# Delaying the FFN work two GRU steps behind the recurrence, with a third hidden-state buffer and a denser early schedule for the x projections

A Trainium2 kernel in raw Bass, reviewed for correctness before it was run.

## The reference

~~~python
import numpy as np
import jax
import jax.numpy as jnp
def _softmax(x, axis=-1):
    return jax.nn.softmax(x, axis=axis)
def _gelu(x):
    return jax.nn.gelu(x, approximate=True)
def _silu(x):
    return jax.nn.silu(x)
def _sigmoid(x):
    return jax.nn.sigmoid(x)
def _layernorm(x, axis=-1, eps=1e-05):
    m = jnp.mean(x, axis=axis, keepdims=True)
    v = jnp.var(x, axis=axis, keepdims=True)
    return (x - m) / jnp.sqrt(v + eps)
def _scatter_add(tgt, idx, src, axis=0):
    return tgt.at[idx].add(src)
def _segment_sum(src, seg, n):
    return jax.ops.segment_sum(src, seg, n)
kernel_name = 'mk_adaln_ffn_d1_seqx_r8_ed85ca'
def setup_inputs(seed: int=0):
    np.random.seed(seed)
    _w = jnp.asarray
    def _rec_inputs():
        import jax
        import jax.numpy as jnp
        _rk = jax.random.key(seed)
        x = -1.394e-06 + 0.9999 * jax.random.normal(jax.random.fold_in(_rk, 1), (32, 32, 256), jnp.float32)
        _lenS = 32 - jax.random.randint(jax.random.fold_in(_rk, 7), (32,), 0, max(1, 32 // 4) + 1, jnp.int32)
        _lenS2 = 32 - jax.random.randint(jax.random.fold_in(_rk, 8), (32,), 0, max(1, 32 // 4) + 1, jnp.int32)
        cond_2048 = -0.00499425 + 1.0058 * jax.random.normal(jax.random.fold_in(_rk, 11), (32, 256), jnp.float32)
        return (x, cond_2048)
    x, cond_2048 = _rec_inputs()
    def _L0_cond_setup():
        import jax, jax.numpy as jnp
        import numpy as np
        B, T, D = (16, 128, 256)
        key = jax.random.key(seed)
        k0, k1, k2, k3 = jax.random.split(key, 4)
        scale = 1.0 / np.sqrt(D)
        return {'initial_state': jax.random.normal(k0, (B, D), jnp.float32), 'inputs': jax.random.normal(k1, (B, T, D), jnp.float32), 'W_ih': jax.random.normal(k2, (D, 3 * D), jnp.float32) * scale, 'W_hh': jax.random.normal(k3, (D, 3 * D), jnp.float32) * scale, 'b_ih': jnp.zeros((3 * D,), jnp.float32), 'b_hh': jnp.zeros((3 * D,), jnp.float32)}
    _L0_cond_all = _L0_cond_setup()
    _L0_cond_in = {k: v for k, v in _L0_cond_all.items() if k in ('W_ih', 'W_hh', 'b_ih', 'b_hh')}
    del _L0_cond_all
    def _L0_ffn_setup():
        import jax, jax.numpy as jnp
        import numpy as np
        H = 256
        I = 128
        K = 8
        E = 128
        TOPK = 4
        EPS = 1e-08
        key = jax.random.key(seed)
        ks = jax.random.split(key, 10)
        s = 0.02
        return {'x': jax.random.normal(ks[0], (4, 256, H), jnp.float32), 'w_router': jax.random.normal(ks[1], (H, E), jnp.float32) * s, 'w_gate': jax.random.normal(ks[2], (H, K * I), jnp.float32) * s, 'w_up': jax.random.normal(ks[3], (H, K * I), jnp.float32) * s, 'w_down': jax.random.normal(ks[4], (I, H), jnp.float32) * s, 'amplitudes': jax.random.normal(ks[5], (E, K, 2), jnp.float32) * 0.1, 'expert_scale': jnp.ones((E,), jnp.float32), 'shared_w_gate': jax.random.normal(ks[6], (H, 2 * I), jnp.float32) * s, 'shared_w_up': jax.random.normal(ks[7], (H, 2 * I), jnp.float32) * s, 'shared_w_down': jax.random.normal(ks[8], (2 * I, H), jnp.float32) * s}
    _L0_ffn_all = _L0_ffn_setup()
    _L0_ffn_in = {k: v for k, v in _L0_ffn_all.items() if k in ('w_router', 'w_gate', 'w_up', 'w_down', 'amplitudes', 'expert_scale', 'shared_w_gate', 'shared_w_up', 'shared_w_down')}
    del _L0_ffn_all
    return {'x': x, 'cond_2048': cond_2048, 'L0_cond_W_ih': _L0_cond_in['W_ih'], 'L0_cond_W_hh': _L0_cond_in['W_hh'], 'L0_cond_b_ih': _L0_cond_in['b_ih'], 'L0_cond_b_hh': _L0_cond_in['b_hh'], 'L0_ffn_w_router': _L0_ffn_in['w_router'], 'L0_ffn_w_gate': _L0_ffn_in['w_gate'], 'L0_ffn_w_up': _L0_ffn_in['w_up'], 'L0_ffn_w_down': _L0_ffn_in['w_down'], 'L0_ffn_amplitudes': _L0_ffn_in['amplitudes'], 'L0_ffn_expert_scale': _L0_ffn_in['expert_scale'], 'L0_ffn_shared_w_gate': _L0_ffn_in['shared_w_gate'], 'L0_ffn_shared_w_up': _L0_ffn_in['shared_w_up'], 'L0_ffn_shared_w_down': _L0_ffn_in['shared_w_down']}
def reference(x, cond_2048, L0_cond_W_ih, L0_cond_W_hh, L0_cond_b_ih, L0_cond_b_hh, L0_ffn_w_router, L0_ffn_w_gate, L0_ffn_w_up, L0_ffn_w_down, L0_ffn_amplitudes, L0_ffn_expert_scale, L0_ffn_shared_w_gate, L0_ffn_shared_w_up, L0_ffn_shared_w_down):
    import jax
    import jax.numpy as jnp
    def _L0_cond_ref(initial_state, inputs, W_ih, W_hh, b_ih, b_hh):
        import jax, jax.numpy as jnp
        import numpy as np
        B, T, D = (16, 128, 256)
        def cell(h, x):
            gi = x @ W_ih + b_ih
            gh = h @ W_hh + b_hh
            i_r, i_z, i_n = jnp.split(gi, 3, axis=-1)
            h_r, h_z, h_n = jnp.split(gh, 3, axis=-1)
            r = jax.nn.sigmoid(i_r + h_r)
            z = jax.nn.sigmoid(i_z + h_z)
            n = jnp.tanh(i_n + r * h_n)
            h_new = (1.0 - z) * n + z * h
            return (h_new, h_new)
        xs = jnp.swapaxes(inputs, 0, 1)
        _, hs = jax.lax.scan(cell, initial_state, xs)
        return jnp.swapaxes(hs, 0, 1)
    def _L0_ffn_ref(x, w_router, w_gate, w_up, w_down, amplitudes, expert_scale, shared_w_gate, shared_w_up, shared_w_down):
        import jax, jax.numpy as jnp
        import numpy as np
        H = 256
        I = 128
        K = 8
        E = 128
        TOPK = 4
        EPS = 1e-08
        B, S, _ = x.shape
        T = B * S
        xt = x.reshape(T, H)
        probs = jax.nn.softmax(xt @ w_router, axis=-1)
        topk_p, topk_idx = jax.lax.top_k(probs, TOPK)
        topk_w = topk_p / (jnp.sum(topk_p, axis=-1, keepdims=True) + EPS)
        gate = (xt @ w_gate).reshape(T, K, I)
        up = (xt @ w_up).reshape(T, K, I)
        basis = jax.nn.silu(gate) * up
        p = amplitudes[..., 0] ** 2 + amplitudes[..., 1] ** 2
        mix = p / (jnp.sum(p, axis=-1, keepdims=True) + EPS)
        mix_sel = mix[topk_idx]
        mixed = jnp.einsum('tek,tki->tei', mix_sel, basis)
        down = jnp.einsum('tei,ih->teh', mixed, w_down)
        coeff = topk_w * expert_scale[topk_idx]
        out = jnp.einsum('teh,te->th', down, coeff)
        shared = jax.nn.silu(xt @ shared_w_gate) * (xt @ shared_w_up) @ shared_w_down
        out = out + shared
        return out.reshape(B, S, H)
    x = x + _L0_ffn_ref(_L0_cond_ref(cond_2048, x, L0_cond_W_ih, L0_cond_W_hh, L0_cond_b_ih, L0_cond_b_hh), L0_ffn_w_router, L0_ffn_w_gate, L0_ffn_w_up, L0_ffn_w_down, L0_ffn_amplitudes, L0_ffn_expert_scale, L0_ffn_shared_w_gate, L0_ffn_shared_w_up, L0_ffn_shared_w_down)
    return x
_drawn_inputs = setup_inputs
def setup_inputs(seed=0):
    import zlib
    import numpy as np
    out = dict(_drawn_inputs(seed))
    spreads = {'L0_cond_b_ih': (0.0, 0.8), 'L0_cond_b_hh': (0.0, 0.8), 'L0_ffn_expert_scale': (1.0, 0.6)}
    factors = {'cond_2048': 8.0,
     'L0_cond_W_ih': 8.0,
     'L0_cond_W_hh': 8.0,
     'L0_ffn_w_router': 8.0,
     'L0_ffn_w_gate': 8.0,
     'L0_ffn_w_up': 8.0,
     'L0_ffn_w_down': 8.0,
     'L0_ffn_amplitudes': 8.0,
     'L0_ffn_shared_w_gate': 8.0,
     'L0_ffn_shared_w_up': 8.0,
     'L0_ffn_shared_w_down': 8.0}
    for name, (base, spread) in spreads.items():
        noise = np.random.default_rng([zlib.crc32(name.encode()), seed]).standard_normal(out[name].shape)
        drawn = base * np.exp(spread * noise) if base else spread * noise
        out[name] = jnp.asarray(drawn.astype(out[name].dtype))
    for name, factor in factors.items():
        out[name] = (out[name] * factor).astype(out[name].dtype)
    return out
~~~

## The kernel before

This version passed the check below.

Parts that the change does not touch are left out, as marked.

~~~python
from contextlib import ExitStack
import concourse.bass as bass
from concourse import mybir
F32 = mybir.dt.float32
F32R = mybir.dt.float32r
BF16 = mybir.dt.bfloat16
ALU = mybir.AluOpType
ACT = mybir.ActivationFunctionType
B, T, D = 32, 32, 256
P = 128
Q = 32
NJ = P // Q
FJ = D // NJ
KB = D // P
TC = P // B
NC = T // TC
E, K, I = 128, 8, 128
TOPK, EPS = 4, 1e-8
UW = 256
NU = K * I // UW + 1
NB = 3
LOWEST, HIGHEST = -3.0e38, 3.0e38
HN, R, Z, IN = 0, FJ, 2 * FJ, 3 * FJ
WARM = 13
EARLY = [4, 5, 6, 7, 8, 9, 12, 13, 10, 14]
EARLY_PAIRS = [[0], [1], [2], [3, 4]]
TURN_PAIR = {1: 2, 5: 4, 7: 6}
KEEP_PAIR = {1: 2, 6: 4, 8: 6}
HI_AT = [(0, 1), (1, 2), (2, 4), (4, 6), (6, 8), (8, 9), (9, 10)]
LO_VECTOR_AT = [[], [1], [3], [5], [], [7], []]
LO_POOL_AT = [[0], [], [2], [4], [6], [8], [9]]
NE = len(EARLY)
def build(nc, x, cond, w_ih, w_hh, b_ih, b_hh, w_router, w_gate, w_up, w_down, amplitudes, expert_scale,
          sw_gate, sw_up, sw_down, out):
    with ExitStack() as ctx:
        def sb(name, shape, dt=F32):
            return ctx.enter_context(nc.sbuf_tensor(name, shape, dt))
        def bank(name):
            return ctx.enter_context(nc.psum_tensor(name, [P, 512], F32))
        def sem(name):
            return ctx.enter_context(nc.semaphore(name))
        whh = sb("whh", [P, KB, 3 * D])
        wih = sb("wih", [P, KB, 3 * D])
        wraw = sb("wraw", [P, KB, 2, UW * NU])
        whi = sb("whi", [P, KB, 2, UW * NU], F32R)
        wlo = sb("wlo", [P, KB, 2, UW * NU], F32R)
        rraw = sb("rraw", [P, KB, E])
# ... lines 48 to 54 left out
        bias = sb("bias", [P, 4 * FJ])
        early = sb("early", [P, NE, 4 * FJ])
        empty = sb("empty", [P, 2 * P], BF16)
        pick4 = sb("pick4", [NJ, NJ, Q])
        ident = sb("ident", [P, P])
        amp = sb("amp", [P, K, 2])
        amp2 = sb("amp2", [P, K, 2])
        pk = sb("pk", [P, K])
        psum_k = sb("psum_k", [P, 1])
        prec = sb("prec", [P, 1])
        scale_e = sb("scale_e", [P, 1])
        mix = sb("mix", [P, K])
        xT = sb("xT", [P, NC, KB, TC * B])
        xtok = sb("xtok", [P, NC, D])
        h0 = sb("h0", [P, FJ])
        hT0 = sb("hT0", [P, FJ])
        hT = sb("hT", [P, 2, KB, TC, B])
        hThi = sb("hThi", [P, 2, KB, TC, B], F32R)
        hTlo = sb("hTlo", [P, 2, KB, TC, B], F32R)
        hhalf = sb("hhalf", [P, FJ])
        trz = sb("trz", [P, 2 * FJ])
        m = sb("m", [P, FJ])
        pre = sb("pre", [P, FJ])
        sc_mul = sb("sc_mul", [P, FJ, 2])
        sc_add = sb("sc_add", [P, FJ, 2])
        sc_out = sb("sc_out", [P, FJ, 2])
        th = sb("th", [P, 2, UW])
        p1 = sb("p1", [P, 2, UW])
        q = sb("q", [P, 2, K * I])
        shared = sb("shared", [P, 2, 2 * I])
        lx = sb("lx", [P, E + TOPK])
        v8 = sb("v8", [P, 8])
        keys = sb("keys", [P, 8])
        negmax = sb("negmax", [P, 1])
        ex = sb("ex", [P, E])
        exsum = sb("exsum", [P, 1])
# ... lines 91 to 95 left out
        emT = sb("emT", [P, P])
        coef = sb("coef", [P, 2, K])
        qc = sb("qc", [P, K * I])
        half = sb("half", [P, 4 * I])
        quarter = sb("quarter", [P, 2 * I])
        mixed = sb("mixed", [P, I])
        dhi = sb("dhi", [P, 2, 3, P], F32R)
        dlo = sb("dlo", [P, 2, 3, P], F32R)
        ot = sb("ot", [P, 2, D])
        gates = [bank("gates0"), bank("gates1")]
        unit_bank = [bank(f"unit{n}") for n in range(NB)]
        route = bank("route")
        turned = bank("turned")
        down = bank("down")
        LOGITS, EMT, COEF = slice(0, 2 * E), slice(2 * E, 3 * E), slice(3 * E, 3 * E + K)
        last_turned, last_down = gates[1], gates[0]
        early_bank = unit_bank + [turned, down]
        pair_bank = {2: route, 4: turned, 6: down}
        scaled_up = qc[:, 0:2 * UW].rearrange("p (n c) -> p n c", n=2)
        ld_bias = sem("ld_bias")
        ld_wih = [sem(f"ld_wih{s}") for s in range(KB)]
        ld_whh = [sem(f"ld_whh{s}") for s in range(KB)]
        ld_h0 = sem("ld_h0")
        ld_xfirst = sem("ld_xfirst")
        ld_xrest = sem("ld_xrest")
        ld_mix = sem("ld_mix")
        ld_routed = [sem(f"ld_routed{pair}") for pair in range(2)]
        ld_shared = sem("ld_shared")
        ld_router = sem("ld_router")
        ld_down = sem("ld_down")
        zeroed = sem("zeroed")
        const_ready = sem("const_ready")
        omz_ready = sem("omz_ready")
        empty_ready = sem("empty_ready")
        lx_ready = sem("lx_ready")
# ... lines 131 to 153 left out
        hhalf_ready = sem("hhalf_ready")
        hThi_ready = sem("hThi_ready")
        hTlo_ready = sem("hTlo_ready")
        logits_ready = sem("logits_ready")
        unit_ready = sem("unit_ready")
        th_ready = sem("th_ready")
        p1_ready = sem("p1_ready")
# ... lines 161 to 176 left out
        TOPK_STEPS = 7
        MIX_STEPS = 5
        PIECES = [(u, s) for u in range(NU) for s in range(KB)]
        LO_VECTOR = sum(LO_VECTOR_AT, [])
        LO_POOL = sum(LO_POOL_AT, [])
        LAST = NC - 1
# ... lines 183 to 198 left out
        def _(sp):
# ... lines 200 to 205 left out
            for pair in range(2):
                cols = slice(2 * UW * pair, 2 * UW * (pair + 1))
                for a, w in enumerate((w_gate, w_up)):
                    sp.dma_start(wraw[:, :, a, cols], w.rearrange("(p s) n -> p s n", s=KB)[:, :, cols])\
                        .then_inc(ld_routed[pair], 16)
                if pair == 0:
# ... lines 212 to 224 left out
                store(p)
            for parity in range(2):
                sp.wait_ge(stored[parity], 16 * (NC // 2))
        @block.gpsimd
        def _(pool):
            pool.wait_ge(zeroed, 2)
            pool.affine_select(out=pick4[:, :, :], in_=pick4[:, :, :], compare_op=ALU.not_equal, fill=1.0,
                               base=0, pattern=[[-1, NJ], [0, Q]], channel_multiplier=1).then_inc(const_ready, 1)
            pool.affine_select(out=ident[:, :], in_=ident[:, :], compare_op=ALU.not_equal, fill=1.0,
                               base=0, pattern=[[-1, P]], channel_multiplier=1).then_inc(const_ready, 1)
            pool.wait_ge(bias_ready, 1)
            pool.tensor_copy(early[:, :, HN:HN + FJ],
                             bias[:, HN:HN + FJ].rearrange("p (o c) -> p o c", o=1).to_broadcast([P, NE, FJ]))\
                .then_inc(early_hn, 1)
            def halves(t):
                c, k = t // TC, t % TC
                pool.wait_ge(hT_ready, t + 2)
                if k == 0 and c >= 2:
                    pool.wait_ge(unit_ready, NU * (c - 1))
                pool.tensor_copy(hThi[:, c % 2, :, k, :], hT[:, c % 2, :, k, :]).then_inc(hThi_ready, 1)
                pool.wait_ge(hThi_ready, t + 1)
                pool.tensor_tensor(hTlo[:, c % 2, :, k, :], hT[:, c % 2, :, k, :],
                                   hThi[:, c % 2, :, k, :].bitcast(F32), ALU.subtract).then_inc(hTlo_ready, 1)
            def scale_basis(p, part):
                if part == 0:
                    pool.wait_ge(coef_ready, p + 1)
                pool.wait_ge(q_ready, NU * p + 2 * (part + 1))
                ks, cols = slice(K // 2 * part, K // 2 * (part + 1)), slice(K // 2 * I * part, K // 2 * I * (part + 1))
                pool.tensor_tensor(qc[:, cols].rearrange("p (k i) -> p k i", i=I),
                                   q[:, p % 2, cols].rearrange("p (k i) -> p k i", i=I),
                                   coef[:, p % 2, ks].rearrange("p (k o) -> p k o", o=1).to_broadcast([P, K // 2, I]),
                                   ALU.mult).then_inc(pool_mix, 1)
            def add_basis(p):
                pool.wait_ge(pool_mix, MIX_STEPS * p + 2)
                pool.tensor_tensor(half[:, :], qc[:, 0:4 * I], qc[:, 4 * I:8 * I], ALU.add).then_inc(pool_mix, 1)
                pool.wait_ge(pool_mix, MIX_STEPS * p + 3)
                pool.tensor_tensor(quarter[:, :], half[:, 0:2 * I], half[:, 2 * I:4 * I], ALU.add)\
                    .then_inc(pool_mix, 1)
                pool.wait_ge(pool_mix, MIX_STEPS * p + 4)
                if p >= 1:
                    pool.wait_ge(turned_ready, p)
                pool.tensor_tensor(mixed[:, :], quarter[:, 0:I], quarter[:, I:2 * I], ALU.add)\
                    .then_inc(pool_mix, 1)
            def lo_piece(i):
                u, s = PIECES[i]
                cols = slice(UW * u, UW * (u + 1))
                pool.wait_ge(w_hi, i + 2)
                pool.tensor_tensor(wlo[:, s, :, cols], wraw[:, s, :, cols], whi[:, s, :, cols].bitcast(F32),
                                   ALU.subtract).then_inc(w_lo_pool, 1)
            def lo_down():
                pool.wait_ge(w_hi, len(PIECES) + 2)
                pool.tensor_tensor(dlo_w[:, :, :], draw[:, :, :], dhi_w[:, :, :].bitcast(F32), ALU.subtract)\
                    .then_inc(w_lo_pool, 1)
            for c in range(NC):
                for k in range(TC):
                    t = TC * c + k
                    halves(t)
                    if t < len(LO_POOL_AT):
                        for i in LO_POOL_AT[t]:
                            lo_piece(i)
                    if k == 3 and c >= 1:
                        scale_basis(c - 1, 0)
                    if k == 0 and c >= 2:
                        scale_basis(c - 2, 1)
                        add_basis(c - 2)
                    if (c, k) == (2, 1):
                        lo_down()
            scale_basis(LAST - 1, 1)
            add_basis(LAST - 1)
            scaled = q[:, LAST % 2, :]
            pool.wait_ge(q_ready, NU * LAST + 3)
            pool.tensor_tensor(half[:, 0:2 * I], scaled[:, 0:2 * I], scaled[:, 2 * I:4 * I], ALU.add)\
                .then_inc(tail_mix, 1)
            pool.wait_ge(tail_mix, 1)
            pool.wait_ge(q_ready, NU * LAST + 4)
            pool.tensor_tensor(quarter[:, :], half[:, 0:2 * I], scaled[:, 4 * I:6 * I], ALU.add).then_inc(tail_mix, 1)
        @block.scalar
        def _(act):
            for name, dst in ((b_ih, bi4), (b_hh, bh4)):
                act.dma_start(dst[:, :, :], name.rearrange("(g j c) -> j g c", g=3, j=NJ)).then_inc(ld_bias, 16)
            act.dma_start(h0[:, :], cond.rearrange("b (j c) -> j b c", j=NJ)).then_inc(ld_h0, 16)
            load_x(act, 0, 2, ld_xfirst)
            def keep_bias():
                act.wait_ge(bias_raised, 1)
                act.activation(bias[:, :], down[:, 0:4 * FJ], ACT.Copy).then_inc(bias_ready, 1)
            def load_gates(t):
                if t == 2:
                    act.wait_ge(bias_ready, 1)
                if t == EARLY[0]:
                    act.wait_ge(early_hn, 1)
                if t in EARLY:
                    act.wait_ge(early_ready, EARLY.index(t) // 2 + 1)
                act.activation(gates[t % 2][:, 0:4 * FJ], early[:, EARLY.index(t), :] if t in EARLY else bias[:, :],
                               ACT.Copy).then_inc(gates_loaded, 1)
            def keep_x_pair(c):
                act.wait_ge(x_raised, c + 2)
                act.activation(xT[:, c:c + 2, :, :].rearrange("p c s n -> p (c s n)"), pair_bank[c][:, 0:4 * P],
                               ACT.Copy)\
                    .then_inc(x_pair_turned, 1)
# ... lines 324 to 335 left out
            def hi_pieces(first, end):
                for u, s in PIECES[first:end]:
                    cols = slice(UW * u, UW * (u + 1))
                    act.wait_ge(ld_routed[u // 2] if u < NU - 1 else ld_shared, 16 * 2)
                    act.activation(whi[:, s, :, cols], wraw[:, s, :, cols], ACT.Copy).then_inc(w_hi, 1)
            def hi_down():
                act.wait_ge(ld_down, 32)
                act.activation(dhi_w[:, :, :], draw[:, :, :], ACT.Copy).then_inc(w_hi, 1)
            def tanh_gate(n):
                act.wait_ge(unit_ready, n + 1)
                if n >= 2:
                    act.wait_ge(p1_ready, n - 1)
# ... lines 348 to 353 left out
            def copy_emT(p):
                act.wait_ge(emT_turned, p + 1)
                act.activation(emT[:, :], route[:, EMT], ACT.Copy).then_inc(emT_ready, 1)
            def scale_up(u):
                n = NU * LAST + 1 + u
                act.wait_ge(unit_ready, n + 1)
                if u == 0:
                    act.wait_ge(coef_ready, NC)
                    act.wait_ge(pool_mix, MIX_STEPS * (LAST - 1) + 3)
                if u >= 2:
                    act.wait_ge(q_ready, n - 1)
                for k in range(2):
                    last = act.activation(scaled_up[:, u % 2, I * k:I * (k + 1)],
                                          unit_bank[n % NB][:, UW + I * k:UW + I * (k + 1)], ACT.Copy,
                                          scale=coef[:, LAST % 2, 2 * u + k:2 * u + k + 1])
                last.then_inc(up_scaled, 1)
            def hi_turned(p, source, parts, step):
                act.wait_ge(turned_ready, step)
                if p >= 2:
                    act.wait_ge(down_ready, p - 1)
                act.activation(dhi[:, p % 2, parts, :], source[:, 0:3 * P].rearrange("p (a b) -> p a b", a=3)[:, parts],
                               ACT.Copy).then_inc(dhi_ready, 1)
            def slot(c, k):
                p, t = c - 1, TC * c + k
                if t + 2 < T:
                    load_gates(t + 2)
                if t == 0:
                    hi_router()
                if t in KEEP_PAIR:
                    keep_x_pair(KEEP_PAIR[t])
                if t < len(HI_AT):
                    hi_pieces(*HI_AT[t])
                if p < 0:
                    return
                if k == 0:
                    if p >= 1:
                        tanh_gate(NU * p - 1)
                elif k == 1:
                    softmax_exp(p)
                    tanh_gate(NU * p)
                elif k == 2:
                    tanh_gate(NU * p + 1)
                    copy_emT(p)
                    if p >= 1:
                        hi_turned(p - 1, turned, slice(0, 3), p)
                elif k == 3:
                    tanh_gate(NU * p + 2)
                    tanh_gate(NU * p + 3)
                    if p == 0:
                        hi_down()
            keep_bias()
            for c in range(NC):
                for k in range(TC):
                    t = TC * c + k
                    tanh_rz(t)
                    tanh_n(t)
                    slot(c, k)
            tanh_gate(NU * LAST - 1)
            softmax_exp(LAST)
            tanh_gate(NU * LAST)
            copy_emT(LAST)
            for u in range(NU - 1):
                scale_up(u)
                tanh_gate(NU * LAST + 1 + u)
                if u == 0:
                    hi_turned(LAST, last_turned, slice(1, 3), LAST)
                if u == 1:
                    hi_turned(LAST - 1, turned, slice(0, 3), LAST + 1)
            hi_turned(LAST, last_turned, slice(0, 1), LAST + 2)
        @block.tensor
        def _(pe):
            def spread_bias(dst):
                for j in range(NJ):
                    last = pe.matmul(dst[Q * j:Q * (j + 1), 0:4 * FJ], pick4[:, j, :], bsum[:, :],
                                     start=True, stop=True, skip_group_check=True)
                return last
            def turn_x(c, dst, half):
                pe.wait_ge(ld_xfirst if c < 2 else ld_xrest, 16 * TC)
                for s in range(KB):
                    last = pe.transpose(dst[:, 2 * P * half + P * s:2 * P * half + P * (s + 1)],
                                        xtok[:, c, :].rearrange("p (f s) -> p s f", s=KB)[:, s, :], ident[:, :])
                last.then_inc(x_raised, 1)
            def wait_x(t):
                if t // TC < 2:
# ... lines 438 to 440 left out
            def x_part(t):
                g = gates[t % 2]
                if t < 2 or t % TC == 0 or t - 1 in EARLY:
                    wait_x(t)
                if t >= 2:
# ... lines 446 to 453 left out
            def early_x_pair(n):
                dst = early_bank[n % len(early_bank)]
                if n == 0:
                    pe.wait_ge(bias_ready, 1)
                if n >= len(early_bank):
                    pe.wait_ge(early_ready, n - len(early_bank) + 1)
                for a, t in enumerate(EARLY[2 * n:2 * n + 2]):
                    wait_x(t)
                    for s in range(KB):
                        for j in range(NJ):
                            last = pe.matmul(dst[Q * j:Q * (j + 1), 4 * FJ * a + R:4 * FJ * (a + 1)], x_block(t, s),
                                             wih[:, s, :].rearrange("p (g j c) -> p j g c", g=3, j=NJ)[:, j],
                                             start=(s == 0), stop=(s == KB - 1), skip_group_check=True)
                last.then_inc(early_raised, 1)
            def turn_x_pair(c):
                if c > 2:
                    pe.wait_ge(x_pair_turned, c // 2 - 1)
                else:
                    pe.wait_ge(x_turned, 2)
                turn_x(c, pair_bank[c], 0)
                turn_x(c + 1, pair_bank[c], 1)
            def h_part(t):
                pe.wait_ge(hT_ready, t + 1)
                if t in EARLY:
                    pe.wait_ge(gates_loaded, t - 1)
                g = gates[t % 2]
                for s in range(KB):
                    if t == 0:
                        pe.wait_ge(ld_whh[s], 32)
                    for j in range(NJ):
                        st = hT0[:, B * s:B * (s + 1)] if t == 0 else hT[:, (t - 1) // TC % 2, s, (t - 1) % TC, :]
                        last = pe.matmul(g[Q * j:Q * (j + 1), HN:HN + 3 * FJ], st,
                                         whh[:, s, :].rearrange("p (g j c) -> p j g c", g=3, j=NJ)[:, j],
                                         start=False, stop=(s == KB - 1), skip_group_check=True)
                last.then_inc(gates_ready, 1)
            def three(dst, p, cols, blocks):
                for s in blocks:
                    for n, (st, w) in enumerate(((hThi, whi), (hThi, wlo), (hTlo, whi))):
                        last = pe.matmul(dst, st[:, p % 2, s, :, :].rearrange("p t b -> p (t b)"), w[:, s, :, cols],
                                         start=(s == 0 and n == 0), stop=(s == KB - 1 and n == 2))
                return last
            def logits(p):
                pe.wait_ge(hThi_ready, TC * (p + 1))
                if p == 0:
                    pe.wait_ge(w_lo, 1)
                else:
                    pe.wait_ge(coef_ready, p)
                for s in range(KB):
                    pe.matmul(route[:, LOGITS], hThi[:, p % 2, s, :, :].rearrange("p t b -> p (t b)"),
                              wrouter[:, s, :, :].rearrange("p a e -> p (a e)"),
                              start=(s == 0), stop=False, skip_group_check=True)
                pe.wait_ge(hTlo_ready, TC * (p + 1))
                for s in range(KB):
                    last = pe.matmul(route[:, 0:E], hTlo[:, p % 2, s, :, :].rearrange("p t b -> p (t b)"),
                                     wrouter[:, s, 0, :], start=False, stop=(s == KB - 1), skip_group_check=True)
                last.then_inc(logits_ready, 1)
            def unit(n, blocks):
                p = n // NU
                u = unit_order(p)[n % NU]
                if p == 0:
                    for s in blocks:
                        i = PIECES.index((u, s))
                        if i in LO_VECTOR:
                            pe.wait_ge(w_lo, LO_VECTOR.index(i) + 2)
                        else:
                            pe.wait_ge(w_lo_pool, LO_POOL.index(i) + 1)
                if n >= NB and 0 in blocks:
                    pe.wait_ge(q_ready, n - NB + 1)
                last = three(unit_bank[n % NB][:, :].rearrange("p (g n) -> p g n", g=2), p,
                             slice(UW * u, UW * (u + 1)), blocks)
                if KB - 1 in blocks:
                    last.then_inc(unit_ready, 1)
            def turn_em(p):
                pe.wait_ge(topk_step, TOPK_STEPS * p + 5)
                pe.transpose(route[:, EMT], em[:, :], ident[:, :]).then_inc(emT_turned, 1)
            def coefficients(p):
                if p == 0:
                    pe.wait_ge(mix_step, 6)
                pe.wait_ge(emT_ready, p + 1)
                pe.matmul(route[:, COEF], emT[:, :], mix[:, :], start=True, stop=True).then_inc(coef_psum, 1)
            def turn_hidden(p):
                pe.wait_ge(q_ready, NU * (p + 1))
                pe.wait_ge(pool_mix, MIX_STEPS * (p + 1))
                if p >= 1:
                    pe.wait_ge(dlo_ready, p)
                pe.transpose(turned[:, 0:P], mixed[:, :], ident[:, :])
                pe.transpose(turned[:, P:2 * P], shared[:, p % 2, 0:P], ident[:, :])
                pe.transpose(turned[:, 2 * P:3 * P], shared[:, p % 2, P:2 * P], ident[:, :]).then_inc(turned_ready, 1)
            def project(p):
                if p == 0:
# ... lines 544 to 547 left out
                for a in range(3):
                    for n, (st, w) in enumerate(((dhi, dhi_w), (dhi, dlo_w), (dlo, dhi_w))):
                        last = pe.matmul(down[:, 0:D], st[:, p % 2, a, :], w[:, a, :],
                                         start=(a == 0 and n == 0), stop=(a == 2 and n == 2))
                last.then_inc(down_ready, 1)
            def last_shared_turned():
                pe.wait_ge(q_ready, NU * LAST + 1)
                for a in range(1, 3):
                    last = pe.transpose(last_turned[:, P * a:P * (a + 1)], shared[:, LAST % 2, P * (a - 1):P * a],
                                        ident[:, :])
                last.then_inc(turned_ready, 1)
            def last_shared_projected():
                pe.wait_ge(dlo_last, 1)
                for a in range(1, 3):
                    for n, (st, w) in enumerate(((dhi, dhi_w), (dhi, dlo_w), (dlo, dhi_w))):
                        pe.matmul(last_down[:, 0:D], st[:, LAST % 2, a, :], w[:, a, :],
                                  start=(a == 1 and n == 0), stop=False, skip_group_check=True)
            def last_mixed_turned():
                pe.wait_ge(tail_mix, 2)
                for n, part in enumerate((quarter[:, 0:I], quarter[:, I:2 * I], q[:, LAST % 2, 6 * I:7 * I],
                                          q[:, LAST % 2, 7 * I:8 * I])):
                    if n == 2:
                        pe.wait_ge(q_ready, NU * NC)
                    last = pe.matmul(last_turned[:, 0:P], part, ident[:, :], start=(n == 0), stop=(n == 3))
                last.then_inc(turned_ready, 1)
            def last_mixed_projected():
                pe.wait_ge(dhi_ready, LAST + 2)
                for n, (st, w) in enumerate(((dhi, dhi_w), (dhi, dlo_w), (dlo, dhi_w))):
                    if n == 2:
                        pe.wait_ge(dlo_last, 2)
                    last = pe.matmul(last_down[:, 0:D], st[:, LAST % 2, 0, :], w[:, 0, :],
                                     start=False, stop=(n == 2), skip_group_check=True)
                last.then_inc(down_ready, 1)
            def filler(c, k):
                p = c - 1
                t = TC * c + k
                if t < len(EARLY_PAIRS):
                    for n in EARLY_PAIRS[t]:
                        early_x_pair(n)
                if t in TURN_PAIR:
                    turn_x_pair(TURN_PAIR[t])
                if p >= 0:
                    if k == 0 and p == 0:
                        pe.wait_ge(early_ready, NE // 2)
                    if k == 0:
                        logits(p)
                        unit(NU * p, range(KB))
                        unit(NU * p + 1, [0])
                    if k == 1:
                        unit(NU * p + 1, [1])
                        unit(NU * p + 2, range(KB))
                    if k == 2:
                        turn_em(p)
                        if p >= 1:
                            turn_hidden(p - 1)
                        unit(NU * p + 3, range(KB))
                        coefficients(p)
                    if k == 3:
                        if p >= 1:
                            project(p - 1)
                        unit(NU * p + 4, range(KB))
            def keep_warm(count):
                for _ in range(count):
                    pe.matmul(turned[:, 0:2 * P], empty[:, 0:P], empty[:, :], start=True, stop=True)
            pe.wait_ge(empty_ready, 1)
            keep_warm(WARM)
            pe.wait_ge(const_ready, 2)
            pe.wait_ge(bias_step, 3)
            for dst in (down, gates[0], gates[1]):
                last = spread_bias(dst)
                if dst is down:
                    last.then_inc(bias_raised, 1)
            keep_warm(4)
            turn_x(0, route, 0)
            turn_x(1, unit_bank[2], 0)
            keep_warm(2)
            x_part(0)
            x_part(1)
            for c in range(NC):
                for k in range(TC):
                    t = TC * c + k
                    h_part(t)
                    if 1 <= t < T - 1 and t + 1 not in EARLY:
                        x_part(t + 1)
                    filler(c, k)
            n = NU * LAST
            logits(LAST)
            unit(n, range(KB))
            unit(n + 1, range(KB))
            turn_em(LAST)
            unit(n + 2, [0])
            coefficients(LAST)
            last_shared_turned()
            unit(n + 2, [1])
            turn_hidden(LAST - 1)
            unit(n + 3, range(KB))
            unit(n + 4, range(KB))
            last_shared_projected()
            project(LAST - 1)
            last_mixed_turned()
            last_mixed_projected()
        @block.vector
        def _(dve):
# ... lines 651 to 663 left out
            def keep_x(c):
                dve.wait_ge(x_raised, c + 1)
                dve.tensor_copy(xT[:, c, :, :].rearrange("p s n -> p (s n)"), (route, unit_bank[2])[c][:, 0:2 * P])\
                    .then_inc(x_turned, 1)
            def keep_early(n):
# ... lines 669 to 680 left out
            def gru_step(t):
# ... lines 682 to 699 left out
                dve.wait_ge(h_ready, t + 1)
                if k == 0 and c >= 2:
                    dve.wait_ge(hTlo_ready, TC * (c - 1))
                dve.transpose(hT[:, c % 2, :, k, :], sc_out[:, :, 1]).then_inc(hT_ready, 1)
                dve.tensor_scalar(natural(hhalf, slice(0, FJ)), by_block(sc_out, 1), 0.5, None, ALU.mult).then_inc(hhalf_ready, 1)
            def lo_router():
                dve.wait_ge(w_hi, 1)
                dve.tensor_tensor(wrouter[:, :, 1, :], rraw[:, :, :],
                                  wrouter[:, :, 0, :].bitcast(F32), ALU.subtract).then_inc(w_lo, 1)
            def lo_piece(i):
                u, s = PIECES[i]
                cols = slice(UW * u, UW * (u + 1))
                dve.wait_ge(w_hi, i + 2)
                dve.tensor_tensor(wlo[:, s, :, cols], wraw[:, s, :, cols], whi[:, s, :, cols].bitcast(F32),
                                  ALU.subtract).then_inc(w_lo, 1)
            def mixing_table(step):
                if step == 0:
# ... lines 717 to 739 left out
            def gated_q(n):
                p = n // NU
                u = unit_order(p)[n % NU]
                dve.wait_ge(p1_ready, n + 1)
                if n % NU == 0 and p >= 2:
                    dve.wait_ge(pool_mix, MIX_STEPS * (p - 2) + 2)
                dst = q[:, p % 2, UW * u:UW * (u + 1)] if u < NU - 1 else shared[:, p % 2, :]
                dve.scalar_tensor_tensor(out=dst, in0=p1[:, n % 2, :], scalar=0.5, in1=unit_bank[n % NB][:, UW:2 * UW],
                                         op0=ALU.mult, op1=ALU.mult).then_inc(q_ready, 1)
            def scaled_q(u):
# ... lines 750 to 754 left out
            def copy_logits(p):
                dve.wait_ge(logits_ready, p + 1)
                dve.tensor_reduce(lx[:, 0:E], route[:, LOGITS].rearrange("p (a e) -> p e a", a=2), mybir.AxisListType.X,
                                  ALU.add).then_inc(lx_ready, 1)
            def topk_max(p):
# ... lines 760 to 781 left out
            def scale_coefficients(p):
                dve.wait_ge(topk_step, TOPK_STEPS * (p + 1))
                dve.wait_ge(coef_psum, p + 1)
                dve.tensor_scalar(coef[:, p % 2, :], route[:, COEF], rec[:, :], 0.5 if p == LAST else 1.0,
                                  ALU.mult, ALU.mult).then_inc(coef_ready, 1)
            def lo_turned(p, source, parts, step):
                dve.wait_ge(dhi_ready, step)
                dve.tensor_tensor(dlo[:, p % 2, parts, :],
                                  source[:, 0:3 * P].rearrange("p (a b) -> p a b", a=3)[:, parts],
                                  dhi[:, p % 2, parts, :].bitcast(F32), ALU.subtract)\
                    .then_inc(dlo_ready if p < LAST else dlo_last, 1)
            def residual(p, source):
                dve.wait_ge(down_ready, p + 1)
                dve.wait_ge(ld_xfirst if p < 2 else ld_xrest, 16 * TC)
                if p >= 2:
                    dve.wait_ge(stored[p % 2], 16 * (p // 2))
                dve.tensor_tensor(ot[:, p % 2, :], source[:, 0:D], xtok[:, p, :], ALU.add).then_inc(out_ready, 1)
            def slot(c, k):
                p, t = c - 1, TC * c + k
                if t < len(EARLY_PAIRS):
                    for n in EARLY_PAIRS[t]:
                        keep_early(n)
                if t == 0:
                    lo_router()
                if t < len(LO_VECTOR_AT):
                    for i in LO_VECTOR_AT[t]:
                        lo_piece(i)
                if p < 0:
                    return
                if k == 0:
                    copy_logits(p)
                    if p == 0:
                        mixing_table(0)
                    topk_max(p)
                    if p == 0:
                        mixing_table(1)
                        mixing_table(2)
                    topk_keys(p)
                    if p >= 1:
                        gated_p1(NU * p - 1)
                    topk_mark(p)
                    if p >= 1:
                        gated_q(NU * p - 1)
                elif k == 1:
                    topk_em(p)
# ... lines 827 to 835 left out
                        mixing_table(5)
                elif k == 2:
                    gated_p1(NU * p + 1)
                    if p >= 1:
                        lo_turned(p - 1, turned, slice(0, 3), p)
                    gated_q(NU * p + 1)
                    scale_coefficients(p)
                elif k == 3:
                    gated_p1(NU * p + 2)
                    gated_p1(NU * p + 3)
                    gated_q(NU * p + 2)
                    gated_q(NU * p + 3)
                    if 1 <= p < LAST - 1:
                        residual(p - 1, down)
            for c in range(NC):
                for k in range(TC):
                    gru_step(TC * c + k)
                    slot(c, k)
            n = NU * LAST
            copy_logits(LAST)
            topk_max(LAST)
            topk_keys(LAST)
            gated_p1(n - 1)
            topk_mark(LAST)
            gated_q(n - 1)
            topk_em(LAST)
            topk_den(LAST)
            gated_p1(n)
            topk_rec(LAST)
            gated_q(n)
            residual(LAST - 2, down)
            scale_coefficients(LAST)
            for u in range(NU - 1):
                gated_p1(n + 1 + u)
                scaled_q(u)
                if u == 0:
                    lo_turned(LAST, last_turned, slice(1, 3), LAST)
                if u == 1:
                    lo_turned(LAST - 1, turned, slice(0, 3), LAST + 1)
            residual(LAST - 1, down)
            lo_turned(LAST, last_turned, slice(0, 1), LAST + 2)
            residual(LAST, last_down)
_INS = ['x', 'cond_2048', 'L0_cond_W_ih', 'L0_cond_W_hh', 'L0_cond_b_ih', 'L0_cond_b_hh', 'L0_ffn_w_router',
        'L0_ffn_w_gate', 'L0_ffn_w_up', 'L0_ffn_w_down', 'L0_ffn_amplitudes', 'L0_ffn_expert_scale',
        'L0_ffn_shared_w_gate', 'L0_ffn_shared_w_up', 'L0_ffn_shared_w_down']
_OUT = ((B, T, D), 'float32')
def kernel(**inputs):
# ... lines 883 to 888 left out
    for name in _INS:
        a = _np.ascontiguousarray(inputs[name])
        arrays[f"in_{name}_dram"] = a
        args.append(nc.dram_tensor(f"in_{name}_dram", a.shape, _mybir.dt.from_np(a.dtype), kind="ExternalInput").ap())
    shape, dtype = _OUT
    out = nc.dram_tensor("out_0_dram", shape, _mybir.dt.from_np(_np.dtype(dtype)), kind="ExternalOutput").ap()
# ... lines 895 to 898 left out
~~~

## The change

The change moves all FFN work of a chunk two recurrence steps later (`SKEW = 2`), so that the opening steps hold only the GRU, the x transposes and the weight splitting. `hThi` and `hTlo` gain a third buffer so that a chunk's halves live long enough for the later FFN. The x projections of steps 16 and 17 join the precomputed set, and the three late x-transpose pairs now stand at steps 1, 3 and 5, all through the `route` bank. The loop bodies of ACT, PE and DVE split into `prepare(t)` and a shifted `slot` or `filler`, Pool's loop gets a shifted `mixing(f)`, and a short tail loop runs the last two shifted slots.

~~~diff
--- before.py
+++ after.py
@@ -21,14 +21,15 @@
 NB = 3
 LOWEST, HIGHEST = -3.0e38, 3.0e38
 HN, R, Z, IN = 0, FJ, 2 * FJ, 3 * FJ
 WARM = 13
-EARLY = [4, 5, 6, 7, 8, 9, 12, 13, 10, 14]
-EARLY_PAIRS = [[0], [1], [2], [3, 4]]
-TURN_PAIR = {1: 2, 5: 4, 7: 6}
-KEEP_PAIR = {1: 2, 6: 4, 8: 6}
-HI_AT = [(0, 1), (1, 2), (2, 4), (4, 6), (6, 8), (8, 9), (9, 10)]
-LO_VECTOR_AT = [[], [1], [3], [5], [], [7], []]
+SKEW = 2
+EARLY = [4, 5, 6, 7, 8, 9, 12, 13, 10, 14, 16, 17]
+EARLY_PAIRS = [[0], [1], [2], [3], [4], [5]]
+TURN_PAIR = {1: 2, 3: 4, 5: 6}
+KEEP_PAIR = {1: 2, 3: 4, 5: 6}
+HI_AT = [(0, 1), (1, 2), (2, 4), (4, 5), (5, 7), (7, 9), (9, 10)]
+LO_VECTOR_AT = [[], [1], [3], [], [5], [7], []]
 LO_POOL_AT = [[0], [], [2], [4], [6], [8], [9]]
 NE = len(EARLY)
 def build(nc, x, cond, w_ih, w_hh, b_ih, b_hh, w_router, w_gate, w_up, w_down, amplitudes, expert_scale,
           sw_gate, sw_up, sw_down, out):
@@ -68,10 +69,10 @@
         xtok = sb("xtok", [P, NC, D])
         h0 = sb("h0", [P, FJ])
         hT0 = sb("hT0", [P, FJ])
         hT = sb("hT", [P, 2, KB, TC, B])
-        hThi = sb("hThi", [P, 2, KB, TC, B], F32R)
-        hTlo = sb("hTlo", [P, 2, KB, TC, B], F32R)
+        hThi = sb("hThi", [P, 3, KB, TC, B], F32R)
+        hTlo = sb("hTlo", [P, 3, KB, TC, B], F32R)
         hhalf = sb("hhalf", [P, FJ])
         trz = sb("trz", [P, 2 * FJ])
         m = sb("m", [P, FJ])
         pre = sb("pre", [P, FJ])
@@ -109,9 +110,9 @@
         down = bank("down")
         LOGITS, EMT, COEF = slice(0, 2 * E), slice(2 * E, 3 * E), slice(3 * E, 3 * E + K)
         last_turned, last_down = gates[1], gates[0]
         early_bank = unit_bank + [turned, down]
-        pair_bank = {2: route, 4: turned, 6: down}
+        pair_bank = {2: route, 4: route, 6: route}
         scaled_up = qc[:, 0:2 * UW].rearrange("p (n c) -> p n c", n=2)
         ld_bias = sem("ld_bias")
         ld_wih = [sem(f"ld_wih{s}") for s in range(KB)]
         ld_whh = [sem(f"ld_whh{s}") for s in range(KB)]
@@ -238,14 +239,14 @@
                 .then_inc(early_hn, 1)
             def halves(t):
                 c, k = t // TC, t % TC
                 pool.wait_ge(hT_ready, t + 2)
-                if k == 0 and c >= 2:
-                    pool.wait_ge(unit_ready, NU * (c - 1))
-                pool.tensor_copy(hThi[:, c % 2, :, k, :], hT[:, c % 2, :, k, :]).then_inc(hThi_ready, 1)
+                if k == 0 and c >= 3:
+                    pool.wait_ge(unit_ready, NU * (c - 2))
+                pool.tensor_copy(hThi[:, c % 3, :, k, :], hT[:, c % 2, :, k, :]).then_inc(hThi_ready, 1)
                 pool.wait_ge(hThi_ready, t + 1)
-                pool.tensor_tensor(hTlo[:, c % 2, :, k, :], hT[:, c % 2, :, k, :],
-                                   hThi[:, c % 2, :, k, :].bitcast(F32), ALU.subtract).then_inc(hTlo_ready, 1)
+                pool.tensor_tensor(hTlo[:, c % 3, :, k, :], hT[:, c % 2, :, k, :],
+                                   hThi[:, c % 3, :, k, :].bitcast(F32), ALU.subtract).then_inc(hTlo_ready, 1)
             def scale_basis(p, part):
                 if part == 0:
                     pool.wait_ge(coef_ready, p + 1)
                 pool.wait_ge(q_ready, NU * p + 2 * (part + 1))
@@ -274,22 +275,27 @@
             def lo_down():
                 pool.wait_ge(w_hi, len(PIECES) + 2)
                 pool.tensor_tensor(dlo_w[:, :, :], draw[:, :, :], dhi_w[:, :, :].bitcast(F32), ALU.subtract)\
                     .then_inc(w_lo_pool, 1)
+            def mixing(f):
+                p, k = f // TC, f % TC
+                if p >= 0 and k == 3:
+                    scale_basis(p, 0)
+                if p >= 1 and k == 0:
+                    scale_basis(p - 1, 1)
+                    add_basis(p - 1)
             for c in range(NC):
                 for k in range(TC):
                     t = TC * c + k
                     halves(t)
                     if t < len(LO_POOL_AT):
                         for i in LO_POOL_AT[t]:
                             lo_piece(i)
-                    if k == 3 and c >= 1:
-                        scale_basis(c - 1, 0)
-                    if k == 0 and c >= 2:
-                        scale_basis(c - 2, 1)
-                        add_basis(c - 2)
-                    if (c, k) == (2, 1):
+                    if t == 2 * TC + 1:
                         lo_down()
+                    mixing(t - TC - SKEW)
+            for f in range(T - TC - SKEW, TC * LAST):
+                mixing(f)
             scale_basis(LAST - 1, 1)
             add_basis(LAST - 1)
             scaled = q[:, LAST % 2, :]
             pool.wait_ge(q_ready, NU * LAST + 3)
@@ -372,18 +378,19 @@
                 if p >= 2:
                     act.wait_ge(down_ready, p - 1)
                 act.activation(dhi[:, p % 2, parts, :], source[:, 0:3 * P].rearrange("p (a b) -> p a b", a=3)[:, parts],
                                ACT.Copy).then_inc(dhi_ready, 1)
-            def slot(c, k):
-                p, t = c - 1, TC * c + k
+            def prepare(t):
                 if t + 2 < T:
                     load_gates(t + 2)
                 if t == 0:
                     hi_router()
                 if t in KEEP_PAIR:
                     keep_x_pair(KEEP_PAIR[t])
                 if t < len(HI_AT):
                     hi_pieces(*HI_AT[t])
+            def slot(f):
+                p, k = f // TC, f % TC
                 if p < 0:
                     return
                 if k == 0:
                     if p >= 1:
@@ -406,9 +413,12 @@
                 for k in range(TC):
                     t = TC * c + k
                     tanh_rz(t)
                     tanh_n(t)
-                    slot(c, k)
+                    prepare(t)
+                    slot(t - TC - SKEW)
+            for f in range(T - TC - SKEW, TC * LAST):
+                slot(f)
             tanh_gate(NU * LAST - 1)
             softmax_exp(LAST)
             tanh_gate(NU * LAST)
             copy_emT(LAST)
@@ -488,9 +498,9 @@
                 last.then_inc(gates_ready, 1)
             def three(dst, p, cols, blocks):
                 for s in blocks:
                     for n, (st, w) in enumerate(((hThi, whi), (hThi, wlo), (hTlo, whi))):
-                        last = pe.matmul(dst, st[:, p % 2, s, :, :].rearrange("p t b -> p (t b)"), w[:, s, :, cols],
+                        last = pe.matmul(dst, st[:, p % 3, s, :, :].rearrange("p t b -> p (t b)"), w[:, s, :, cols],
                                          start=(s == 0 and n == 0), stop=(s == KB - 1 and n == 2))
                 return last
             def logits(p):
                 pe.wait_ge(hThi_ready, TC * (p + 1))
@@ -498,14 +508,14 @@
                     pe.wait_ge(w_lo, 1)
                 else:
                     pe.wait_ge(coef_ready, p)
                 for s in range(KB):
-                    pe.matmul(route[:, LOGITS], hThi[:, p % 2, s, :, :].rearrange("p t b -> p (t b)"),
+                    pe.matmul(route[:, LOGITS], hThi[:, p % 3, s, :, :].rearrange("p t b -> p (t b)"),
                               wrouter[:, s, :, :].rearrange("p a e -> p (a e)"),
                               start=(s == 0), stop=False, skip_group_check=True)
                 pe.wait_ge(hTlo_ready, TC * (p + 1))
                 for s in range(KB):
-                    last = pe.matmul(route[:, 0:E], hTlo[:, p % 2, s, :, :].rearrange("p t b -> p (t b)"),
+                    last = pe.matmul(route[:, 0:E], hTlo[:, p % 3, s, :, :].rearrange("p t b -> p (t b)"),
                                      wrouter[:, s, 0, :], start=False, stop=(s == KB - 1), skip_group_check=True)
                 last.then_inc(logits_ready, 1)
             def unit(n, blocks):
                 p = n // NU
@@ -577,16 +587,16 @@
                         pe.wait_ge(dlo_last, 2)
                     last = pe.matmul(last_down[:, 0:D], st[:, LAST % 2, 0, :], w[:, 0, :],
                                      start=False, stop=(n == 2), skip_group_check=True)
                 last.then_inc(down_ready, 1)
-            def filler(c, k):
-                p = c - 1
-                t = TC * c + k
+            def prepare(t):
                 if t < len(EARLY_PAIRS):
                     for n in EARLY_PAIRS[t]:
                         early_x_pair(n)
                 if t in TURN_PAIR:
                     turn_x_pair(TURN_PAIR[t])
+            def filler(f):
+                p, k = f // TC, f % TC
                 if p >= 0:
                     if k == 0 and p == 0:
                         pe.wait_ge(early_ready, NE // 2)
                     if k == 0:
@@ -628,9 +638,12 @@
                     t = TC * c + k
                     h_part(t)
                     if 1 <= t < T - 1 and t + 1 not in EARLY:
                         x_part(t + 1)
-                    filler(c, k)
+                    prepare(t)
+                    filler(t - TC - SKEW)
+            for f in range(T - TC - SKEW, TC * LAST):
+                filler(f)
             n = NU * LAST
             logits(LAST)
             unit(n, range(KB))
             unit(n + 1, range(KB))
@@ -795,18 +808,19 @@
                 dve.wait_ge(ld_xfirst if p < 2 else ld_xrest, 16 * TC)
                 if p >= 2:
                     dve.wait_ge(stored[p % 2], 16 * (p // 2))
                 dve.tensor_tensor(ot[:, p % 2, :], source[:, 0:D], xtok[:, p, :], ALU.add).then_inc(out_ready, 1)
-            def slot(c, k):
-                p, t = c - 1, TC * c + k
+            def prepare(t):
                 if t < len(EARLY_PAIRS):
                     for n in EARLY_PAIRS[t]:
                         keep_early(n)
                 if t == 0:
                     lo_router()
                 if t < len(LO_VECTOR_AT):
                     for i in LO_VECTOR_AT[t]:
                         lo_piece(i)
+            def slot(f):
+                p, k = f // TC, f % TC
                 if p < 0:
                     return
                 if k == 0:
                     copy_logits(p)
@@ -849,9 +863,12 @@
                         residual(p - 1, down)
             for c in range(NC):
                 for k in range(TC):
                     gru_step(TC * c + k)
-                    slot(c, k)
+                    prepare(TC * c + k)
+                    slot(TC * c + k - TC - SKEW)
+            for f in range(T - TC - SKEW, TC * LAST):
+                slot(f)
             n = NU * LAST
             copy_logits(LAST)
             topk_max(LAST)
             topk_keys(LAST)
~~~

## The check

The check is the build for the chip, then a run in the instruction-level simulator with its race detector on. The run must end, and the outputs must be finite and agree with the reference within bounds. The ways it can end:

A. it passes
B. a data race: two accesses to the same memory (SBUF, PSUM or DRAM) that nothing orders, a PSUM bank conflict among them
C. a semaphore race: a wait that different increments can meet, or an increment or clear that is not ordered with a wait and can change what the wait sees
D. deadlock or hang: instructions wait on each other for ever, whether the build finds the cycle, the simulator stops, or the run times out
E. NaN or inf turns up in an output or on the way
F. wrong values: finite, but they differ from the reference by more than the check allows
G. a read of memory that was never written or still holds another tile's data, or an access out of bounds
H. the build refuses the kernel: no space, an operand or instruction that the hardware rules do not allow, or a check of the builder such as low-precision accumulation
I. the chip stops the program with an error

## The review, before the run

**Skew and tail.** `f = t - TC - SKEW` is negative for t < 6, so the `p >= 0` guards skip it. The main loop ends at f = 25. `range(T - TC - SKEW, TC * LAST)` adds f = 26 and 27, which are chunk 6 with k = 2 and 3, on all four engines. FFN order between engines is unchanged. Safe.

**hThi/hTlo.** Chunk c overwrites chunk c-3. `pool.wait_ge(unit_ready, NU * (c - 2))` covers the last unit of c-3, and PE issues the logits of c-3 before it. That unit runs at PE step 4c-3, before Pool's step 4c, so there is no cycle. Every reader uses `p % 3`. `hT` keeps two buffers, and its `hTlo_ready` guard is unchanged. Safe.

**Weight splitting.** `HI_AT` still covers pieces 0 to 9. `w_hi` after ACT steps 0 to 6 is 2, 3, 5, 6, 8, 10, 11. Pool needs 2 at step 0, then 4, 6, 8, 10 and 11 at steps 2 to 6. DVE needs 3, 5, 7 and 9 at steps 1, 2, 4 and 5. All are met within the same step. `lo_down` needs 12, which `hi_down` gives at f = 3, t = 9. Safe.

**Early pairs.** Pair 5 reuses `unit0` after `early_ready >= 1`. `unit(0)` writes that bank only after `early_ready >= NE // 2`, which is 6. Steps 16 and 17 need the second x pair, and ACT keeps it at step 3. `load_gates(16)` needs `early_ready` 6, reached at DVE step 5. Two 256-column results fill one bank. Safe.

**Deadlock.** `keep_x_pair(4)` needs `x_raised` 6 from PE step 3. `keep_x_pair(6)` needs 8 from PE step 5, and PE's own wait there is `x_pair_turned >= 2`, met at ACT step 3. No cycle found.

**SBUF.** The growth is about 1 KiB per partition for each half buffer and 2 KiB for `early`. No space problem.

**The route bank.** This deserves the least trust. `pair_bank = {2: route, 4: route, 6: route}` puts three transposes through the bank that the logits use.
- Pair 4 waits for pair 2's evacuation, and pair 6 waits for pair 4's, through `pe.wait_ge(x_pair_turned, c // 2 - 1)`.
- Pair 6 is written at PE step 5. ACT reads `route[:, 0:512]` in `prepare(5)`, after `tanh_n(5)` and `load_gates(7)`, and only then raises `x_pair_turned` to 3.
- `logits(0)` now runs at PE step 6 and writes `route[:, 0:256]` with `start=True`.

PE's waits between these two points are as follows.
- `hT_ready >= 7` comes from DVE step 5. That needs `tanh_n(5)`, which ACT issues before the read.
- `gates_loaded >= 5` is `load_gates(6)`, in ACT `prepare(4)`.
- `early_ready >= 6` is `keep_early(5)`, first in DVE's `prepare(5)`, ahead of the `lo_piece(7)` that would wait on later ACT work. Its body is elided, but its evident input is PE's early bank.
- `hThi_ready >= 4` and `w_lo >= 1` were met long before.

No `x_part` runs at PE steps 5 or 6, because 6 and 7 are in `EARLY`, so `wait_x` does not help. The first ACT work that would prove the read finished is `tanh_rz(6)`, and PE does not wait on it before the logits.

Nothing on PE therefore waits for `x_pair_turned >= 3` before the bank is overwritten. In the old schedule pair 6 used `down`, and `project(0)` reached it through `dhi_ready`, which ACT raises after the read. `route` then held only pair 2, which the early pairs waited for.

The Trainium skill's PSUM page says a TensorE write and a ScalarE read of one bank and quadrant must be kept apart by synchronisation. In time the read may well finish during `h_part(6)`, so the values could come out right. A detector that follows ordering should still report the pair.

**Numerics.** The arithmetic is unchanged; steps 16 and 17 take the existing early-add path.

Chances: A 15%, B 75%, C 2%, D 3%, E 0.5%, F 2%, G 1%, H 1%, I 0.5%.
Forecast: B

## The result

The version failed with a data race.

~~~text
PsumBankConflict: PSUM bank conflict (core 0): PE WRITE(route) and the earlier Activation READ(route) both use PSUM bank 5, partitions 0-31, and nothing orders them: the earlier instruction is Activation instruction #43 and engine PE is only synchronized with Activation instructions through #41. Two engines may not access one 2048-byte PSUM bank within the same 32-partition quadrant at the same time, reads included and whether or not their bytes overlap (here partitions 0-127 on Activation and 0-127 on PE): the bank is one single-ported RAM per partition and the hardware does not arbitrate. On trn2 the NEFF runs to completion and NRT reports TRAINIUM_NC_ERROR_TYPE_PSUM_COLLISION (NRT_EXEC_COMPLETED_WITH_ERR, code 1004), a colliding read can return corrupted data and a colliding Activation or DVE write is mostly dropped; measured for every pairing of a PE write, an Activation read or write and a DVE read or write in one block, clean across quadrants and across banks. Order the two with a semaphore wait, or put them on different banks. (neuron-cc's scheduler fences such pairs, in a pass concourse does not run; Tile serializes the accesses to each PSUM bank.)
Prior Instruction I-417 : ACT Activation wait:S[x_raised]>=8 out=[dt.float32@xT_set+1536:[[2048, 128], [1, 512]]] in=[dt.float32@route_set:[[512, 128], [1, 512]], 0, 1, 0] func=ActivationFunctionType.Copy  update:S[x_pair_turned]++1
Current Instruction I-1087 :  PE Matmult wait:S[w_lo]>=1 out=[dt.float32@route_set:[[512, 128], [1, 256]]] in=[dt.float32r@wrouter_set:[[512, 128], [1, 256]], dt.float32r@hThi_set:[[768, 128], [1, 128]]] start_tensor_calc=True stop_tensor_calc=False tile_size=(128, 128) tile_position=(0, 0) 
~~~

## The repair

A later version passed the same check. Against the failing version:

~~~diff
--- before.py
+++ after.py
@@ -593,18 +593,19 @@
                     for n in EARLY_PAIRS[t]:
                         early_x_pair(n)
                 if t in TURN_PAIR:
                     turn_x_pair(TURN_PAIR[t])
             def filler(f):
                 p, k = f // TC, f % TC
                 if p >= 0:
                     if k == 0 and p == 0:
                         pe.wait_ge(early_ready, NE // 2)
+                        pe.wait_ge(x_pair_turned, 3)
                     if k == 0:
                         logits(p)
                         unit(NU * p, range(KB))
                         unit(NU * p + 1, [0])
                     if k == 1:
                         unit(NU * p + 1, [1])
                         unit(NU * p + 2, range(KB))
                     if k == 2:
                         turn_em(p)
~~~

## Why

**The fault.** `pair_bank = {2: route, 4: route, 6: route}` together with `TURN_PAIR = {1: 2, 3: 4, 5: 6}` and `KEEP_PAIR = {1: 2, 3: 4, 5: 6}` puts the last x pair into `route` at step 5. The skewed FFN first uses that bank one step later: `filler(t - TC - SKEW)` gives f = 0 at t = 6, and `logits(0)` writes `route[:, LOGITS]`. No wait on PE orders the ACT read before that write.

**Identifying the pair.** The prior instruction waits for `S[x_raised]>=8` and writes `xT_set+1536`. In `keep_x_pair`, c + 2 = 8 gives c = 6, and 6 × KB × TC × B = 6 × 256 = 1536, so it is `keep_x_pair(6)` in ACT `prepare(5)`. The current instruction waits for `S[w_lo]>=1`, writes 256 columns of `route` and has start but not stop. That is the first matmul of `logits(0)`, the only call that takes the `p == 0` branch.

**The gap.** `x_pair_turned` is raised once per pair, so it becomes 3 only when ACT has finished reading pair 6. The largest value that the printed code has PE wait for before the logits is 2, in `turn_x_pair(6)`, from `pe.wait_ge(x_pair_turned, c // 2 - 1)`. PE's later waits do not reach that read:
- `hT_ready >= 7` in `h_part(6)` comes from DVE step 5, which needs ACT's tanh work of step 5. In code order that stands before `load_gates(7)` and `keep_x_pair(6)`.
- `gates_loaded >= 5` is `load_gates(6)`, in `prepare(4)`.
- `early_ready >= 6` is DVE's `keep_early(5)`, issued ahead of its `lo_piece(7)`.
- `hThi_ready >= 4` is Pool's `halves(3)`, and `w_lo >= 1` is DVE's `lo_router` at step 0.

`load_gates(7)` directly precedes `keep_x_pair(6)`. If it is #42 and the read is #43, then "only synchronized with Activation instructions through #41" means PE knows of ACT work up to `tanh_n(5)` and no further. The body of `tanh_n` is left out, so that last label is inferred.

**Why the old schedule passed.** Of the three late pairs, only pair 2 used `route`, and pair 6 used `down`. PE's early pair for steps 8 and 9 needs the x of chunk 2, so by inference from `wait_x`, whose body is partly left out, PE had waited for pair 2 before it wrote logits. Three changes meet in the fault: pair 6 moved to `route`, its read moved to step 5, and the first logits moved to step 6.

**The repair.** One line does it: `pe.wait_ge(x_pair_turned, 3)` in `filler`, in the branch for f = 0, before `logits(p)`. The increment sits on the ACT activation itself, so reaching 3 means the read of `route` has completed. Every later PE write to `route` follows in PE's program order, so one wait is enough. It is a cure: it adds the missing order and leaves the schedule and the banks as they are.

The wait adds no cycle. ACT's read needs `x_raised >= 8`, which PE raises in `turn_x_pair(6)` at step 5, and the new wait stands later on PE, at step 6. The repaired version passed, so the third half buffer, the split into `prepare` and shifted slots, the tail loops and the longer `EARLY` list could stay as they are.

**Alternative, not run.** Going back to `down` for pair 6 would meet early pair 4, which lands in `early_bank[4]`, also `down`, at step 4. `turn_x_pair` has no wait on `early_ready`.

**Not settled.** The message shows missing order. It does not show whether the read and the write would overlap in time.

## On a chip

It can do harm: the Trainium skill's page on PSUM says a TensorE write and a ScalarE read that overlap in one bank and quadrant raise a collision, the run ends with status 1004, and the read mostly returns wrong data, which here would be the x of chunks 6 and 7 in `xT`. The harm comes only if PE reaches `logits(0)` before ACT has finished reading, and nothing shown measures that timing on a chip.

## The review in hindsight

The review forecast the right letter and named the right pair: `keep_x_pair(6)` reading `route` against `logits(0)` writing it. The step that decided it was listing every PE wait between the two and asking of each whether it proves the ACT read finished. That led to "Nothing on PE therefore waits for `x_pair_turned >= 3` before the bank is overwritten", which is the wait the repair adds.

One sentence is inexact: "The first ACT work that would prove the read finished is `tanh_rz(6)`". In ACT `prepare(5)` the call `hi_pieces(*HI_AT[t])` follows `keep_x_pair`, so `w_hi` from pieces 7 and 8 would prove it sooner. The review half says so when it notes that `lo_piece(7)` "would wait on later ACT work". The conclusion stands, because PE waits on none of that before the logits.

## What to carry to other kernels

When a schedule shift or a bank reassignment gives one PSUM bank a new pair of neighbours, find the last reader of the old contents and the first writer of the new, and name the wait that joins them. For each wait the writer's engine passes, trace it to the last instruction it proves on the reader's engine; a wait on work issued just before the read proves nothing about the read. A counter that orders each reuse within one family, as `x_pair_turned` does for the pairs, does not by itself order the family's last read before another user's first write; check which wait does.
